# A change to a kernel

A Trainium2 kernel in raw Bass. Each change is traced through the code before it is run; then its result is given, and at the end why.

## The inputs

From the reference program:

~~~python
kernel_name = 'mk_vit_tower_cls_d2_tok_img256_r4_a3536b'
~~~

The reference program's inputs, by name, type and shape:

~~~text
x: float32 [32, 64, 64, 1]
cls_tok: float32 [1, 1, 64]
L0_tok_p_w: float32 [32, 3]
L0_tok_p_b: float32 [32]
L0_tok_fw: float32 [4, 2, 32, 32, 12, 12, 2]
L0_tok_w1_w: float32 [4, 32, 32]
L0_tok_w1_b: float32 [4, 32]
L0_tok_w2_w: float32 [4, 32, 32]
L0_tok_w2_b: float32 [4, 32]
L0_tok_q1_w: float32 [4, 32]
L0_tok_q1_b: float32 [4]
L0_tok_q2_w: float32 [1, 4]
L0_tok_q2_b: float32 [1]
L0_attn_Wq_comp: float32 [64, 64]
L0_attn_Wkv_comp: float32 [64, 64]
L0_attn_Wqc: float32 [64, 48]
L0_attn_Wqr: float32 [64, 16]
L0_attn_Wkc: float32 [64, 48]
L0_attn_Wkr: float32 [64, 16]
L0_attn_Wv: float32 [64, 64]
L0_ffn_attention_mask: float32 [8, 1, 1, 1024]
L0_ffn_wr: float32 [64, 1]
L0_ffn_br: float32 [1]
L0_ffn_w1: float32 [64, 256]
L0_ffn_b1: float32 [256]
L0_ffn_w2: float32 [256, 64]
L0_ffn_b2: float32 [64]
L1_ffn_Wq_pk: float32 [64, 512]
L1_ffn_pk_keys: float32 [2, 64, 8, 32]
L1_ffn_Wq: float32 [64, 512]
L1_ffn_keys_table: float32 [32768, 64]
L1_ffn_values_table: float32 [32768, 64]
L1_ffn_Wo: float32 [512, 64]
~~~

## The kernel

This version passes the check below. Parts that the changes do not touch are left out, as marked.

~~~python
from contextlib import ExitStack
import numpy as np
import concourse.bass as bass
# ... lines 4 to 9 stand in the diff
B = 32
S = 64
CH = 32
LAYERS = 4
KY = 12
KX = 24
NQ = 4
T = S + 1
PAIRS = B // 2
CHUNKS = 4
PPC = PAIRS // CHUNKS
BPC = B // CHUNKS
OG = CH // 4
YH = 2
# ... lines 24 to 106 left out
def grow(ap, axis, n):
    shape = list(ap.shape)
    return ap.unsqueeze(axis).to_broadcast(shape[:axis] + [n] + shape[axis:])
def wait_for(m, eng, sem, value):
    eng.wait_ge(sem, value)
    if not isinstance(value, int):
        eng.sem_inc(m["waits"], 1)
def spectrum_of_input(nc, io, m):
    with ExitStack() as ctx:
        def sb(name, shape):
            return ctx.enter_context(nc.sbuf_tensor(name, shape, F32))
        def sem(name):
            return ctx.enter_context(nc.semaphore(name))
# ... lines 120 to 128 left out
        base = sb("base", [67, YH, NQ, 32])
# ... lines 130 to 137 left out
        bank = [ctx.enter_context(nc.psum_tensor(f"prep_bank{i}", [128, 512], F32)) for i in range(2)]
        loads = sem("small_loads")
# ... lines 140 to 273 left out
HEADPART = PLAN_MIX + BLOCKS + PLAN_TURN
FULL, SHORT = 48, 32
TAIL = BLOCKS
ITEMS = HEADPART + CHUNKS * FULL + TAIL
ACT_ITEMS = (HEADPART + 1) // 2 + CHUNKS * FULL // 2
DVE_ITEMS = ITEMS - ACT_ITEMS
# ... lines 280 to 283 left out
def fourier_layers(nc, io, m):
    with ExitStack() as ctx:
        def sb(name, shape):
            return ctx.enter_context(nc.sbuf_tensor(name, shape, F32))
        def sem(name):
            return ctx.enter_context(nc.semaphore(name))
# ... lines 290 to 297 left out
        at = sb("act_t", [128, PPC, OG * 4, 2, KY])
# ... lines 299 to 303 left out
        bank = [ctx.enter_context(nc.psum_tensor(f"bank{i}", [128, 512], F32)) for i in range(8)]
# ... lines 305 to 309 left out
        ta = sem("ring_taken_by_act")
        td = sem("ring_taken_by_dve")
        dc_in = sem("dc_bias_added")
# ... lines 313 to 316 left out
        q_in = sem("head_added")
# ... lines 318 to 321 left out
        def C(name, rows=128):
# ... lines 323 to 329 stand in the diff
        def pe_layer(pe, l, last):
            f, a, d = bases(l)
            def taken(j, a=a, d=d):
                wait_for(m, pe, ta, a + by_act(j))
                if j > 0:
                    wait_for(m, pe, td, d + by_dve(j))
# ... lines 336 to 347 left out
            for blk in range(BLOCKS):
                for mem in range(2):
                    slot(j)
                    rows = slice(64 * mem, 64 * mem + 64)
# ... lines 352 to 357 left out
            for blk in range(BLOCKS):
                slot(j)
                taken(2 * blk + 1)
                ins = pe.matmul(ring[j % 4][:, 0:BN], w1[:, :], g[:, BN * blk:BN * blk + BN])
# ... lines 362 to 368 stand in the diff
                    for i in range(3):
# ... lines 370 to 386 left out
        def pe_chunk(pe, l, ch, last, size):
# ... lines 388 to 418 left out
            first = j
            def inv_y(k):
                slot(first + k)
# ... lines 422 to 428 stand in the diff
                if k + 2 < 2 * OG:
# ... lines 430 to 576 left out
        with nc.Block() as block:
# ... lines 578 to 597 left out
            def _(act):
                def copy(o, i):
# ... lines 600 to 605 stand in the diff
            @block.vector
            def _(dve):
                def relu(o, i):
# ... lines 609 to 621 stand in the diff
# ... lines 622 to 628 left out
        bank = [ctx.enter_context(nc.psum_tensor(f"tok{i}", [128, 512], F32)) for i in range(4)]
        loads = ctx.enter_context(nc.semaphore("head_loads"))
# ... lines 631 to 662 left out
TOK = B * T
# ... lines 664 to 699 left out
def tc(m, name, rows=None):
    c, r, w = TCOL[name]
    return m["tok_const"][0:rows or r, c:c + w]
class Chain:
    def __init__(self, eng, sem, base=0, m=None):
        self.eng, self.sem, self.base, self.n, self.m = eng, sem, base, 0, m
    def __call__(self, ins):
        self.n += 1
        ins.then_inc(self.sem, 1)
        self.eng.wait_ge(self.sem, self.base + self.n)
        if self.m:
            self.eng.sem_inc(self.m["waits"], 1)
def norm_sems(ctx, nc, name):
    return {k: ctx.enter_context(nc.semaphore(f"{name}_{k}")) for k in ("input", "squared", "spread", "rooted", "done", "chain")}
def norm_vector(dve, n, k, link, x, y, sq, s, centre=True):
# ... lines 715 to 722 left out
        dve.tensor_scalar(v, v, 1.0 / S, EPS, ALU.mult, ALU.add).then_inc(n["spread"], 1)
    else:
        dve.tensor_scalar(v, v, TINY, None, ALU.max).then_inc(n["spread"], 1)
# ... lines 726 to 738 left out
def turn_tokens(pe, ident, x, bank, full, n=0):
# ... lines 740 to 780 left out
    dve.tensor_reduce(z, probs, AX.X, ALU.add).then_inc(a["summed"], 1)
# ... lines 782 to 784 left out
    dve.tensor_tensor(probs, probs, grow(z, 2, T), ALU.mult).then_inc(a["probs"], 1)
# ... lines 786 to 799 left out
        def sb(name, shape):
            return ctx.enter_context(nc.sbuf_tensor("la_" + name, shape, F32))
        def sem(name):
            return ctx.enter_context(nc.semaphore("la_" + name))
        h, xn, sq, s, xt, probs, probs_t = (m[k] for k in ("h", "xn", "sq", "stats", "xt", "probs", "probs_t"))
# ... lines 805 to 810 left out
        bank = [ctx.enter_context(nc.psum_tensor(f"la_bank{i}", [128, 512], F32)) for i in range(8)]
        loads, wfull, wtaken, tfull, ttaken = sem("loads"), sem("wfull"), sem("wtaken"), sem("tfull"), sem("ttaken")
# ... lines 813 to 815 left out
        ident = tc(m, "ident")
# ... lines 817 to 888 left out
        def sb(name, shape):
            return ctx.enter_context(nc.sbuf_tensor("ff_" + name, shape, F32))
        def sem(name):
            return ctx.enter_context(nc.semaphore("ff_" + name))
        h, xn, sq, s, xt, probs = (m[k] for k in ("h", "xn", "sq", "stats", "xt", "probs"))
# ... lines 894 to 898 left out
        bank = [ctx.enter_context(nc.psum_tensor(f"ff_bank{i}", [128, 512], F32)) for i in range(8)]
        loads, tfull, ttaken, wide = sem("loads"), sem("tfull"), sem("ttaken"), sem("wide")
# ... lines 901 to 903 left out
        ident = tc(m, "ident")
# ... lines 905 to 972 left out
                link(dve.tensor_tensor(ties[:, :, :], probs[:, :, :], grow(tc(m, "ident")[0:T, 0:T], 1, B), ALU.mult))
                link(dve.tensor_reduce(own, ties[:, :, :], AX.X, ALU.add))
                link(dve.tensor_tensor(ties[:, :, :], probs[:, :, :], grow(own, 2, T), ALU.is_equal))
                link(dve.tensor_tensor(ties[:, :, :], ties[:, :, :], grow(tc(m, "before"), 1, B), ALU.mult))
# ... lines 977 to 988 left out
KT = (TOK + 127) // 128
CHN = TOK // 5
def similarity_attention(nc, io, m):
    with ExitStack() as ctx:
        def sb(name, shape):
            return ctx.enter_context(nc.sbuf_tensor("sa_" + name, shape, F32))
        def sem(name):
            return ctx.enter_context(nc.semaphore("sa_" + name))
        h, xn, sq, s = (m[k] for k in ("h", "xn", "sq", "stats"))
# ... lines 998 to 1003 left out
        bank = [ctx.enter_context(nc.psum_tensor(f"sa_bank{i}", [128, 512], F32)) for i in range(8)]
        tfull, ttaken, ffull, ftaken, zero = sem("tfull"), sem("ttaken"), sem("ffull"), sem("ftaken"), sem("zero")
        sfull, exped, afull, ataken, ofull, otaken = (sem(x) for x in ("sfull", "exped", "afull", "ataken", "ofull", "otaken"))
        n = norm_sems(ctx, nc, "sa_norm")
        ident = tc(m, "ident")
        REST = TOK - 128 * (KT - 1)
        with nc.Block() as block:
# ... lines 1011 to 1018 left out
            def _(pe):
# ... lines 1020 to 1029 left out
                with pe.Fori(0, 5) as c:
# ... lines 1031 to 1053 stand in the diff
                    ins.then_inc(ofull, 1)
            @block.scalar
            def _(act):
# ... lines 1057 to 1062 stand in the diff
                        act.activation(e[:, t % 3, :], bank[t % 3][:, 0:CHN], ACT.Exp).then_inc(exped, 1)
                norm_scalar(act, n, 3, sq[:, :, :], m["probs"][:, :, 0:S], s)
            @block.vector
            def _(dve):
                link = Chain(dve, n["chain"])
                norm_vector(dve, n, 1, link, h[:, :, :], xn[:, :, :], sq[:, :, :], s)
                dve.engine_nop().then_inc(n["input"], 1)
                norm_vector(dve, n, 2, link, xn[:, :, :], xn[:, :, :], sq[:, :, :], s, centre=False)
                dve.wait_ge(zero, 2)
                for g in range(3):
                    dve.wait_ge(ffull, g + 1)
                    k = min(8, KT - 8 * g)
# ... lines 1075 to 1080 stand in the diff
                for g, (b0, nb) in enumerate(GROUPS):
# ... lines 1082 to 1086 left out
                dve.scalar_tensor_tensor(out=sq[:, :, :], in0=xn[:, :, :], scalar=0.8, in1=att[:, :, 0:S],
                                         op0=ALU.mult, op1=ALU.add).then_inc(n["input"], 1)
                norm_vector(dve, n, 3, link, sq[:, :, :], sq[:, :, :], m["probs"][:, :, 0:S], s, centre=False)
                link(dve.tensor_tensor(h[:, :, :], h[:, :, :], sq[:, :, :], ALU.add))
HEADS = 8
KEYS = 64
# ... lines 1093 to 1099 stand in the diff
def memory_attention(nc, io, m):
    with ExitStack() as ctx:
        def sb(name, shape, dt=F32):
            return ctx.enter_context(nc.sbuf_tensor("me_" + name, shape, dt))
        def sem(name):
# ... lines 1105 to 1112 stand in the diff
        numbers = sb("numbers", [128, TOP])
        first_row = sb("first_row", [128, HEADS])
# ... lines 1115 to 1117 left out
        sim = sb("sim", [128, GROUPS_K, KEYS])
        rest = sb("rest", [128, GROUPS_K, KEYS])
# ... lines 1120 to 1131 stand in the diff
        rows = sb("rows", [128, HEADS, TOP], U32)
# ... lines 1133 to 1156 stand in the diff
        vo_full, vo_taken, s_full, s_taken = sem("vo_full"), sem("vo_taken"), sem("scores_full"), sem("scores_taken")
# ... lines 1158 to 1174 stand in the diff
                    ins = dve.match_replace(out=rest[0:R, g, :], in_to_replace=vals[0:R, g, a], in_values=sim[0:R, g, :], imm_value=NEG)
# ... lines 1176 to 1195 left out
            for g in range(HEADS):
                ins = dve.max(out=best[0:R, g, b], in_=pairs[0:R, g, :])
# ... lines 1198 to 1245 stand in the diff
                dve.tensor_tensor(probs[:, u0:u0 + nu, :], bank[ATT[g]][0:T, 0:T * nu].rearrange("p (u t) -> p u t", t=T),
                                  grow(tc(m, "causal"), 1, nu), ALU.add).then_inc(s_taken, 1)
            dve.wait_ge(s_taken, 3 * t + 3)
            dve.tensor_reduce(mx[:, :], probs[:, :, :], AX.X, ALU.max).then_inc(attending, 1)
            dve.wait_ge(attending, 3 * t + 1)
            dve.tensor_tensor(probs[:, :, :], probs[:, :, :], grow(mx[:, :], 2, T), ALU.subtract).then_inc(shifted, 1)
        def attend_b(dve, t):
# ... lines 1253 to 1257 left out
            dve.tensor_tensor(probs[:, :, :], probs[:, :, :], grow(z[:, :], 2, T), ALU.mult).then_inc(p_ready, 1)
        def attend_c(dve, t):
            dve.wait_ge(out_full, t + 1)
# ... lines 1261 to 1266 stand in the diff
                attend_a(dve, t - 1)
# ... lines 1268 to 1271 left out
            sum_rows(dve, t, 0, choose_next)
# ... lines 1273 to 1281 stand in the diff
            return bank[ATT[g]][0:T, T * i:T * i + T], (u0 + i) // 2, (u0 + i) % 2
        def tensor_scores(pe, t):
# ... lines 1284 to 1289 left out
            for g, (u0, nu) in enumerate(UNIT_BANKS):
                for i in range(nu):
                    o, hd, b = unit(g, u0, i)
                    ins = pe.matmul(o, qt[:, hd, T * b:T * b + T], kvt[0:S, hd, b, :])
                ins.then_inc(s_full, 1)
        def tensor_out(pe, t):
            wait_for(m, pe, p_ready, t + 1)
            for g, (u0, nu) in enumerate(UNIT_BANKS):
                for i in range(nu):
                    ins = pe.transpose(unit(g, u0, i)[0], probs[:, u0 + i, :], ident[0:T, 0:T])
# ... lines 1300 to 1331 stand in the diff
                           xt[:, bass.ds(2 * T * t, 2 * T)].rearrange("p (b t) -> p b t", b=2)[:, :, 0:S], ACT.Copy)\
               .then_inc(x_ready, 1)
        def copy_xq(act, t):
            act.wait_ge(q_full, 3 * t)
            act.activation(xq[:, :], xt[:, bass.ds(2 * T * t, 2 * T)], ACT.Copy).then_inc(xq_ready, 1)
        def copy_sim(act, u, R):
# ... lines 1338 to 1341 left out
            ins.then_inc(sim_ready, 1)
        def exp_weights(act, u, R):
            act.wait_ge(w_shifted, u + 1)
            act.activation(best[0:R], best[0:R], ACT.Exp).then_inc(w_exped, 1)
        def scalar_tile(act, t, ahead=True, choose_next=True, attend=True):
# ... lines 1347 to 1352 stand in the diff
                    act.activation(vo[:, 8 * i:8 * i + 8, :].rearrange("p u d -> p (u d)"), bank[KVB[i]][0:T, :], ACT.Copy).then_inc(vo_taken, 1)
            if ahead:
                copy_sim(act, t + 3, 128)
# ... lines 1356 to 1363 stand in the diff
                    act.activation(probs_t[:, u0:u0 + nu, :].rearrange("p u t -> p (u t)"), bank[ATT[g]][0:T, 0:T * nu], ACT.Copy)\
                       .then_inc(p_taken, 1)
            for g, (h0, nh) in enumerate(Q_BANKS):
# ... lines 1367 to 1411 stand in the diff
                wait_for(m, pe, ttaken, NG)
# ... lines 1413 to 1423 stand in the diff
                tensor_tile(pe, TILES - 2, ahead=False)
                tensor_tile(pe, TILES - 1, ahead=False)
                tensor_scores(pe, TILES - 1)
                tensor_out(pe, TILES - 1)
            @block.scalar
            def _(act):
                norm_scalar(act, n, 1, xn[:, :, :], sq[:, :, :], s)
                act.wait_ge(folded, GROUPS_K)
                for i in range(2):
                    act.activation(fold[:, 512 * i:512 * i + 512], bank[5 + i][0:S, :], ACT.Copy).then_inc(fold_taken, 1)
                take_turned(act, xt, bank, tfull, ttaken)
                act.wait_ge(ttaken, NG)
                act.activation(xtile[:, 0:B], xt[:, 0:TOK].rearrange("p (b t) -> p b t", t=T)[:, :, S], ACT.Copy).then_inc(x_ready, 1)
# ... lines 1437 to 1442 stand in the diff
                copy_sim(act, 2, 128)
# ... lines 1444 to 1449 stand in the diff
                scalar_tile(act, TILES - 2, ahead=False)
# ... lines 1451 to 1461 left out
            @block.vector
# ... lines 1463 to 1469 stand in the diff
                    r, c = slice(B * q, B * q + B), slice(4 * q, 4 * q + 4)
                    dve.tensor_copy(wts_cls[r], best[0:B, :, c])
# ... lines 1472 to 1478 stand in the diff
                post(dve, 1, 1)
# ... lines 1480 to 1490 stand in the diff
                vector_tile(dve, 0, attend=False)
# ... lines 1492 to 1500 left out
        def sb(name, shape):
            return ctx.enter_context(nc.sbuf_tensor(name, shape, F32))
# ... lines 1503 to 1520 left out
        m["xn"] = sb("xn", [T, B, S])
        m["sq"] = sb("sq", [T, B, S])
# ... lines 1523 to 1541 left out
def laid_out(i):
# ... lines 1543 to 1578 left out
    a["pk_k"] = f["L1_ffn_pk_keys"].transpose(3, 0, 2, 1).reshape(32, GROUPS_K, KEYS)
# ... lines 1580 to 1585 stand in the diff
    return {k: np.ascontiguousarray(v) for k, v in a.items()}
def kernel(**inputs):
# ... lines 1588 to 1591 left out
    io = {k: nc.dram_tensor("in_" + k, v.shape, mybir.dt.from_np(v.dtype), kind="ExternalInput").ap() for k, v in arrays.items()}
    out = nc.dram_tensor("out_h", (B, T, S), F32, kind="ExternalOutput").ap()
    program(nc, io, out)
    got = run_bass_kernel_spmd(nc, [{"in_" + k: v for k, v in arrays.items()}], core_ids=[0])
    return got.results[0]["out_h"]
~~~

## The check

Each version is built for the chip and then run in the instruction-level simulator with its race detector on. The run must end, and the outputs must be finite and agree with the reference within bounds. A version can fail by a data race, a semaphore race, a deadlock, NaN or inf, wrong values, a read of memory that it has not written, or a refusal by the build. The simulator fills memory that was never written with NaN and refuses most reads of bytes that still belong to an earlier tile. The race detector takes semaphore waits and drains, with what follows from them, as order. Queue order serves between TensorE's matmuls and transposes, except in the row-tile case below; on another engine it does not order a compute instruction's write after an earlier compute instruction's read, whatever the distance. It also counts as data races, when nothing orders them, two engines on one PSUM bank and 32-partition quadrant, reads included; two matmuls from different row tiles of one tiling mode into one bank and quadrant; and two Pool instructions in which different Q7 cores both read or both write the same 16 partitions, the cores being counted from each operand's start partition. A wait on an engine's compute instruction covers its earlier compute instructions. Most reads of SBUF or PSUM bytes last written under another tensor's name are refused, padding included.

## Change 1, to the kernel above

~~~diff
--- before.py
+++ after.py
@@ -4,6 +4,7 @@
 from concourse import mybir
 F32 = mybir.dt.float32
 U32 = mybir.dt.uint32
+BF16 = mybir.dt.bfloat16
 ALU = mybir.AluOpType
 ACT = mybir.ActivationFunctionType
 AX = mybir.AxisListType
@@ -323,7 +324,7 @@
             c, _, w = COL[name]
             return cst[0:rows, c:c + w]
         def bases(l):
-            return l * ITEMS, l * ACT_ITEMS, l * DVE_ITEMS
+            return l * ITEMS, l * ACT_ITEMS + 1, l * DVE_ITEMS + 1
         def chunk_bases(l, ch, size):
             f, a, d = bases(l)
             return f + HEADPART + ch * size, a + by_act(HEADPART - 1) + ch * (size // 2), d + by_dve(HEADPART - 1) + ch * (size // 2)
@@ -362,7 +363,7 @@
                 ins.then_inc(full, 1)
                 j += 1
             taken(j - 1)
-            wait_for(m, pe, dc_in, 2 * l + 1)
+            wait_for(m, pe, dc_in, 2 * l + 2)
             for p in range(PAIRS):
                 for half in range(2):
                     slot(j)
@@ -422,7 +423,7 @@
                 if k % 2 == 0:
                     taken(8 + k // 2)
                 pe.matmul(b(first + k)[:, :], C(f"inv_y{k % 2}", 96), zt[:, k // 2]).then_inc(full, 1)
-            wait_for(m, pe, q_in, 2 * n)
+            wait_for(m, pe, q_in, 2 * n + 1)
             inv_y(0)
             inv_y(1)
             for k in range(2 * OG):
@@ -600,6 +601,7 @@
                     return act.activation(o, i, ACT.Copy)
                 def relu(o, i):
                     return act.activation(o, i, ACT.Relu)
+                act.sem_inc(ta, 1)
                 with act.Fori(0, LAYERS - 1) as l:
                     take_layer(act, copy, relu, 0, l, False)
                 take_layer(act, copy, relu, 0, LAYERS - 1, True)
@@ -609,13 +611,15 @@
                     return dve.tensor_scalar(o, i, 0.0, None, ALU.max)
                 def small_weights(l):
                     at_l = bass.ds(l, 1)
-                    dve.wait_ge(dc_in, 2 * l)
+                    dve.wait_ge(dc_in, 2 * l + 1)
                     dve.tensor_copy(w1[:, :], m["mix1"][:, at_l, :].rearrange("p l o -> p (l o)"))
                     dve.tensor_copy(w2[:, :], m["mix2"][:, at_l, :].rearrange("p l o -> p (l o)"))
                     dve.tensor_scalar(dc[:, 0:1], m["dc1"][:, at_l], float(S), None, ALU.mult)
                     dve.tensor_scalar(dc[:, 1:2], m["dc2"][:, at_l], float(S), None, ALU.mult)
                     dve.tensor_tensor(hw[:, :, :], grow(C("eye32"), 1, OG * NQ),
                                       grow(m["head_w"][:, at_l, :].rearrange("p l c -> p (l c)"), 2, 32), ALU.mult).then_inc(ready, 1)
+                for start_at_one in (td, dc_in, q_in):
+                    dve.sem_inc(start_at_one, 1)
                 with dve.Fori(0, LAYERS - 1) as l:
                     small_weights(l)
                     take_layer(dve, dve.tensor_copy, relu, 1, l, False)
@@ -1031,23 +1035,23 @@
                     q = ft[:, bass.ds(c * CHN, CHN)]
                     def score(t):
                         if t >= 3:
-                            wait_for(m, pe, exped, c * KT + t - 2)
+                            wait_for(m, pe, exped, c * KT + t - 1)
                         elif t == 0:
-                            wait_for(m, pe, exped, c * KT)
+                            wait_for(m, pe, exped, c * KT + 1)
                         pe.matmul(bank[t % 3][:, 0:CHN], ft[:, 128 * t:128 * t + 128], q).then_inc(sfull, 1)
                     score(0)
                     score(1)
-                    wait_for(m, pe, ataken, c)
+                    wait_for(m, pe, ataken, c + 1)
                     for t in range(KT):
                         if t + 2 < KT:
                             score(t + 2)
-                        wait_for(m, pe, exped, c * KT + t + 1)
+                        wait_for(m, pe, exped, c * KT + t + 2)
                         ins = pe.matmul(bank[4][0:T, 0:CHN], ftok[:, t, :], e[:, t % 3, :], start=(t == 0), stop=(t == KT - 1))
                     ins.then_inc(afull, 1)
-                pe.wait_ge(ataken, 5)
+                pe.wait_ge(ataken, 6)
                 for g, (b0, nb) in enumerate(GROUPS):
                     if g == 1:
-                        pe.wait_ge(exped, 5 * KT)
+                        pe.wait_ge(exped, 5 * KT + 1)
                     for i in range(nb):
                         b = b0 + i
                         ins = pe.transpose(bank[g][0:T, T * i:T * i + T], att_t[:, T * b:T * b + T], ident[0:T, 0:T])
@@ -1057,6 +1061,7 @@
                 norm_scalar(act, n, 1, xn[:, :, :], sq[:, :, :], s)
                 norm_scalar(act, n, 2, xn[:, :, :], sq[:, :, :], s)
                 take_turned(act, ft, bank, tfull, ttaken)
+                act.sem_inc(exped, 1)
                 with act.Fori(0, 5) as c:
                     for t in range(KT):
                         act.wait_ge(sfull, c * KT + t + 1)
@@ -1075,6 +1080,7 @@
                     r = REST if g == 2 else 128
                     dve.tensor_copy(ftok[0:r, 8 * g:8 * g + k, 0:S], bank[g][0:r, 0:S * k].rearrange("p (t d) -> p t d", d=S))\
                        .then_inc(ftaken, 1)
+                dve.sem_inc(ataken, 1)
                 with dve.Fori(0, 5) as c:
                     dve.wait_ge(afull, c + 1)
                     dve.tensor_copy(att_t[:, bass.ds(c * CHN, CHN)], bank[4][0:T, 0:CHN]).then_inc(ataken, 1)
@@ -1093,7 +1099,12 @@
 TOP = 16
 GROUPS_K = 2 * HEADS
 TILES = B // 2
-SLOTS = 4
+DENSE = 3
+GH = HEADS - DENSE
+SUM_PARTS = ((0, 3), (3, GH))
+CHUNKS_K = KEYS ** 2 // 128
+BATCHES = CHUNKS_K // 4
+BIG = 1e4
 UNITS = 2 * HEADS
 UNIT_BANKS = ((0, 7), (7, 7), (14, 2))
 Q_BANKS = ((0, 3), (3, 3), (6, 2))
@@ -1105,8 +1116,6 @@
             return ctx.enter_context(nc.semaphore("me_" + name))
         h, xn, sq, s, xt = (m[k] for k in ("h", "xn", "sq", "stats", "xt"))
         ident = tc(m, "ident")
-        pkw = sb("pkw", [32, GROUPS_K, S])
-        pkk = sb("pkk", [32, GROUPS_K, KEYS])
         fold = sb("fold", [S, GROUPS_K * KEYS])
         wq = sb("wq", [S, HEADS, S])
         wo = sb("wo", [128, HEADS, S])
@@ -1120,12 +1129,13 @@
         vals = sb("vals", [128, GROUPS_K, TOP])
         pos = sb("pos", [128, GROUPS_K, TOP], U32)
         posf = sb("posf", [128, GROUPS_K, TOP])
-        pairs = sb("pairs", [128, HEADS, TOP * TOP])
+        work = sb("work", [128, HEADS * TOP * TOP])
+        pairs = work[:, :].rearrange("p (h c) -> p h c", h=HEADS)
         best = sb("best", [128, HEADS, TOP])
         cell = sb("cell", [128, HEADS, TOP], U32)
         half = sb("half", [128, 2, HEADS * TOP], U32)
         halff = sb("halff", [128, 2, HEADS * TOP])
-        hot = sb("hot", [128, HEADS * TOP, TOP])
+        hot = work[:, :].rearrange("p (k i) -> p k i", i=TOP)
         picked = sb("picked", [128, 2, HEADS * TOP])
         total = sb("total", [128, HEADS])
         rows_next = sb("rows_next", [128, HEADS, TOP], U32)
@@ -1133,24 +1143,47 @@
         wts = sb("wts", [128, HEADS, TOP])
         rows_cls = sb("rows_cls", [128, HEADS, TOP // 4], U32)
         wts_cls = sb("wts_cls", [128, HEADS, TOP // 4])
-        got = sb("got", [128, SLOTS, TOP, 128])
-        prod = sb("prod", [128, TOP, 128])
+        got = sb("got", [128, GH, TOP, 128])
+        spread32 = got[:, 0:2].rearrange("p s j c -> p (s j c)")
+        pk = got[0:32, 2].rearrange("p j c -> p (j c)").rearrange("p (w g k) -> p w g k", w=2, g=GROUPS_K)
+        prod = work[:, :].rearrange("p (j c) -> p j c", c=128)
+        tab = sb("tab", [128, DENSE, CHUNKS_K, 128])
+        spread = sb("spread", [128, CHUNKS_K, 128], BF16)
+        minus = sb("minus", [128, 128], BF16)
+        keys64 = sb("keys64", [128, KEYS])
+        ranks = sb("ranks", [128, DENSE, 2, TOP])
+        threshold = sb("threshold", [128, 1])
+        below = sb("below", [128, DENSE, 2, KEYS])
+        steps = sb("steps", [128, DENSE, 2, KEYS])
+        inv_z = sb("inv_z", [128, DENSE])
+        left = sb("left", [128, DENSE * 128])
+        split = [sb(f"split{i}", [128, DENSE * 128], BF16) for i in range(3)]
+        steps_t = sb("steps_t", [128, DENSE * 128], BF16)
+        penalty = sb("penalty", [128, 2, 512], BF16)
+        wt = sb("wt", [128, 2, 512])
         kv = sb("kv", [128, HEADS, 128])
         kvt = sb("kvt", [128, HEADS, 2, T])
         kvt_cls = sb("kvt_cls", [128, HEADS, B])
         qt = sb("qt", [S, HEADS, 2 * T])
         vo = sb("vo", [T, UNITS, S])
-        probs = sb("probs", [T, UNITS, T])
-        probs_t = sb("probs_t", [T, UNITS, T])
+        probs, probs_t = (m[k][:, :, :].rearrange("p b d -> p (b d)")[:, 0:UNITS * T].rearrange("p (u t) -> p u t", t=T)
+                          for k in ("sq", "xn"))
         mx, z = sb("mx", [T, UNITS]), sb("z", [T, UNITS])
         bank = [ctx.enter_context(nc.psum_tensor(f"me_bank{i}", [128, 512], F32)) for i in range(8)]
-        SIM, KVB, ATT, OUT = (0, 1), (2, 3), (4, 5, 6), 7
+        SIM = KVB = (0, 1)
+        DS, ATT, OUT = (2, 3), (4, 5, 6), 7
         loads, tfull, ttaken, folded, fold_taken = (sem(x) for x in ("loads", "tfull", "ttaken", "folded", "fold_taken"))
         x_ready, sim_full, sim_ready, sim_used = (sem(x) for x in ("x_ready", "sim_full", "sim_ready", "sim_used"))
         w_shifted, w_exped, posted = sem("w_shifted"), sem("w_exped"), sem("rows_posted")
         slot_free, summed = sem("slot_free"), sem("summed")
-        gathered = [sem(f"gathered{i}") for i in range(SLOTS)]
+        gathered = [sem(f"gathered{i}") for i in range(GH)]
         cls_posted, cls_gathered, cls_summed = sem("cls_posted"), sem("cls_gathered"), sem("cls_summed")
+        spread_made, tab_loaded = sem("spread_made"), sem("table_loaded")
+        LOADS = 9 + DENSE
+        dense_ready, dense_turned, top_part, rest1, mid_part, low_part = (sem(x) for x in (
+            "dense_ready", "dense_turned", "top_part", "rest1", "mid_part", "low_part"))
+        marks_full, penalty_made, ds_full, wt_made, dense_summed, dense_taken = (sem(x) for x in (
+            "marks_full", "penalty_made", "dense_scores_full", "wt_made", "dense_summed", "dense_taken"))
         cls_turned, cls_taken = sem("cls_turned"), sem("cls_taken")
         kv_turned, kvt_ready = sem("kv_turned"), sem("kvt_ready")
         xq_ready, q_full, q_taken = sem("xq_ready"), sem("q_full"), sem("q_taken")
@@ -1158,17 +1191,25 @@
         shifted, exped, p_ready, p_turned, p_taken = (sem(x) for x in ("shifted", "exped", "probs", "probs_turned", "probs_taken"))
         out_full, out_added = sem("out_full"), sem("out_added")
         n = norm_sems(ctx, nc, "me_norm")
-        chosen = sem("choice_steps")
+        chosen_cls, chosen = sem("class_choice_steps"), sem("choice_steps")
         attending = sem("attend_steps")
-        CHOICE = 20
+        CHOICE = 27
         def choose(dve, u, R, part):
-            link = Chain(dve, chosen, u * CHOICE + (0 if part == 1 else 3), m)
+            cls = R == B
+            G = HEADS if cls else GH
+            before = 0 if part == 1 else 3
+            link = Chain(dve, chosen_cls, before) if cls else Chain(dve, chosen, (u - 1) * CHOICE + before, m)
             a, b = slice(0, 8), slice(8, TOP)
             if part == 1:
                 wait_for(m, dve, sim_ready, u + 1)
                 for g in range(GROUPS_K):
                     ins = dve.max(out=vals[0:R, g, a], in_=sim[0:R, g, :])
                 link(ins)
+                if not cls:
+                    wait_for(m, dve, dense_turned, u)
+                    for i in range(2):
+                        g = slice(HEADS * i + GH, HEADS * i + HEADS)
+                        dve.tensor_tensor(below[:, :, i, :], sim[:, g, :], grow(vals[:, g, 0], 2, KEYS), ALU.subtract)
                 for g in range(GROUPS_K):
                     dve.max_index(out=pos[0:R, g, a], in_max=vals[0:R, g, a], in_values=sim[0:R, g, :])
                 for g in range(GROUPS_K):
@@ -1198,48 +1239,127 @@
             link(ins)
             for g in range(HEADS):
                 dve.max_index(out=cell[0:R, g, b], in_max=best[0:R, g, b], in_values=pairs[0:R, g, :])
-            dve.tensor_copy(total[0:R, :], best[0:R, :, 0]).then_inc(chosen, 1)
-            link.n += 1
-            wait_for(m, dve, chosen, link.base + link.n)
+            link(dve.tensor_copy(total[0:R, :], best[0:R, :, 0]))
             dve.tensor_tensor(best[0:R], best[0:R], grow(total[0:R, :], 2, TOP), ALU.subtract).then_inc(w_shifted, 1)
             c = cell[0:R].rearrange("p h k -> p (h k)")
             dve.tensor_scalar(half[0:R, 0, :], c, 4, None, ALU.logical_shift_right)
             dve.tensor_scalar(half[0:R, 1, :], c, TOP - 1, None, ALU.bitwise_and)
             link(dve.tensor_copy(posf[0:R], pos[0:R]))
             link(dve.tensor_copy(halff[0:R], half[0:R]))
+            iota = numbers[0:R, :]
             for i in range(2):
-                link(dve.tensor_tensor(hot[0:R], grow(halff[0:R, i, :], 2, TOP), grow(numbers[0:R, :], 1, HEADS * TOP), ALU.is_equal))
-                hot4 = hot[0:R].rearrange("p (h k) i -> p h k i", h=HEADS)
-                link(dve.tensor_tensor(hot4, hot4, grow(posf[0:R, HEADS * i:HEADS * i + HEADS, :], 2, TOP), ALU.mult))
-                link(dve.tensor_reduce(picked[0:R, i, :], hot[0:R], AX.X, ALU.add))
-            p0 = picked[0:R, 0, :]
-            dve.wait_ge(w_exped, u + 1)
+                H = HEADS if i == 0 else G
+                marks = hot[0:R, 0:H * TOP, :]
+                link(dve.tensor_tensor(marks, grow(halff[0:R, i, 0:H * TOP], 2, TOP), grow(iota, 1, H * TOP), ALU.is_equal))
+                if i == 0 and not cls:
+                    link(dve.tensor_reduce(ranks[:, :, 0, :], hot[:, GH * TOP:, :].rearrange("p (h k) i -> p h i k", h=DENSE), AX.X, ALU.add))
+                marks = hot[0:R, 0:G * TOP, :]
+                marks4 = marks.rearrange("p (h k) i -> p h k i", h=G)
+                link(dve.tensor_tensor(marks4, marks4, grow(posf[0:R, HEADS * i:HEADS * i + G, :], 2, TOP), ALU.mult))
+                link(dve.tensor_reduce(picked[0:R, i, 0:G * TOP], marks, AX.X, ALU.add))
+            if not cls:
+                places = work[:, :].rearrange("p (i n k) -> p i n k", i=2, n=KEYS)
+                numbered = grow(grow(keys64[:, :], 1, 2), 3, TOP)
+                for d in range(DENSE):
+                    at = posf[:, :, :].rearrange("p (i h) k -> p i h k", i=2)[:, :, GH + d, :]
+                    link(dve.tensor_tensor(places, grow(at, 2, KEYS), numbered, ALU.is_equal))
+                    link(dve.tensor_tensor(places, places, grow(ranks[:, d], 2, KEYS), ALU.mult))
+                    dve.tensor_reduce(steps[:, d], places, AX.X, ALU.add).then_inc(dense_ready, 1)
+                    wait_for(m, dve, dense_ready, DENSE * (u - 1) + d + 1)
+            p0 = picked[0:R, 0, 0:G * TOP]
+            wait_for(m, dve, w_exped, u + 1)
             dve.tensor_reduce(total[0:R, :], best[0:R], AX.X, ALU.add)
-            link(dve.scalar_tensor_tensor(out=p0, in0=picked[0:R, 1, :], scalar=float(KEYS), in1=p0, op0=ALU.mult, op1=ALU.add))
+            link(dve.scalar_tensor_tensor(out=p0, in0=picked[0:R, 1, 0:G * TOP], scalar=float(KEYS), in1=p0, op0=ALU.mult, op1=ALU.add))
             dve.reciprocal(total[0:R, :], total[0:R, :])
-            p0h = p0.rearrange("p (h k) -> p h k", h=HEADS)
-            link(dve.tensor_tensor(rows_next[0:R], p0h, grow(first_row[0:R, :], 2, TOP), ALU.add))
-            dve.tensor_tensor(best[0:R], best[0:R], grow(total[0:R, :], 2, TOP), ALU.mult).then_inc(chosen, 1)
-            link.n += 1
-            dve.wait_ge(chosen, link.base + link.n)
-            assert 3 + link.n == CHOICE, link.n
+            link(dve.tensor_tensor(rows_next[0:R, 0:G, :], p0.rearrange("p (h k) -> p h k", h=G), grow(first_row[0:R, 0:G], 2, TOP), ALU.add))
+            link(dve.tensor_tensor(best[0:R], best[0:R], grow(total[0:R, :], 2, TOP), ALU.mult))
+            assert cls or 3 + link.n == CHOICE, 3 + link.n
         def post(dve, u, f):
-            hs = slice(HEADS // 2 * f, HEADS // 2 * f + HEADS // 2)
+            hs = slice(*SUM_PARTS[f])
             dve.tensor_copy(wts[:, hs, :], best[:, hs, :])
+            if f == 1:
+                dve.tensor_copy(inv_z[:, :], total[:, GH:])
             dve.tensor_copy(rows[:, hs, :], rows_next[:, hs, :]).then_inc(posted, 1)
         def sum_rows(dve, t, f, post_next):
             if f == 0:
                 dve.wait_ge(kv_turned, 2 * t)
-            for i in range(HEADS // 2):
-                hd = HEADS // 2 * f + i
-                dve.wait_ge(gathered[i], 16 * TOP * (2 * t + f + 1))
-                dve.tensor_tensor(prod[:, :, :], got[:, i], grow(wts[:, hd, :], 2, 128), ALU.mult).then_inc(slot_free, 1)
-                dve.wait_ge(slot_free, SLOTS + 8 * t + hd + 1)
-                dve.tensor_reduce(kv[:, hd, :], prod[:, :, :].rearrange("p j c -> p c j"), AX.X, ALU.add).then_inc(summed, 1)
-                dve.wait_ge(summed, 8 * t + hd + 1)
+            for hd in range(*SUM_PARTS[f]):
+                dve.wait_ge(gathered[hd], 16 * TOP * (t + 1))
+                dve.tensor_tensor(prod, got[:, hd], grow(wts[:, hd, :], 2, 128), ALU.mult).then_inc(slot_free, 1)
+                dve.wait_ge(slot_free, GH + GH * t + hd + 1)
+                dve.tensor_reduce(kv[:, hd, :], prod.rearrange("p j c -> p c j"), AX.X, ALU.add).then_inc(summed, 1)
+                dve.wait_ge(summed, GH * t + hd + 1)
             if post_next:
+                if f == 1:
+                    dve.wait_ge(dense_taken, DENSE * t + DENSE)
                 post(dve, t + 2, f)
                 dve.wait_ge(posted, 2 * t + 2 + f + 1)
+        def dense_turn(pe, t):
+            wait_for(m, pe, dense_ready, DENSE * t + DENSE)
+            for k, x in enumerate((below, steps)):
+                for d in range(DENSE):
+                    ins = pe.transpose(bank[DS[k]][:, 128 * d:128 * d + 128], x[:, d].rearrange("p i k -> p (i k)"), ident[:, :])
+            ins.then_inc(dense_turned, 1)
+        def split_scalar(act, t):
+            D = DENSE * 128
+            act.wait_ge(dense_turned, t + 2)
+            act.activation(split[0][:, :], bank[DS[0]][:, 0:D], ACT.Copy).then_inc(top_part, 1)
+            act.activation(steps_t[:, :], bank[DS[1]][:, 0:D], ACT.Copy)
+            act.wait_ge(rest1, t + 1)
+            act.activation(split[1][:, :], left[:, :], ACT.Copy).then_inc(mid_part, 1)
+        def split_vector(dve, t):
+            dve.wait_ge(top_part, t + 1)
+            dve.tensor_tensor(left[:, :], bank[DS[0]][:, 0:DENSE * 128], split[0][:, :], ALU.subtract).then_inc(rest1, 1)
+            dve.wait_ge(mid_part, t + 1)
+            dve.tensor_tensor(split[2][:, :], left[:, :], split[1][:, :], ALU.subtract).then_inc(low_part, 1)
+        def dense_tensor(pe, t, d):
+            first = (DENSE * t + d) * BATCHES
+            tokens = slice(128 * d, 128 * d + 128)
+            def marks(b):
+                if b >= 2:
+                    wait_for(m, pe, penalty_made, first + b - 1)
+                for i in range(4):
+                    ins = pe.matmul(bank[SIM[b % 2]][:, 128 * i:128 * i + 128], spread[:, 4 * b + i, :], steps_t[:, tokens])
+                ins.then_inc(marks_full, 1)
+            def scores(b):
+                if b >= 2:
+                    wait_for(m, pe, wt_made, first + b - 1)
+                for i in range(4):
+                    for k in range(3):
+                        pe.matmul(bank[DS[b % 2]][:, 128 * i:128 * i + 128], spread[:, 4 * b + i, :], split[k][:, tokens],
+                                  start=(i == 0 and k == 0), stop=False)
+            marks(0)
+            if d == 0:
+                wait_for(m, pe, low_part, t + 1)
+            scores(0)
+            for b in range(BATCHES):
+                if b + 1 < BATCHES:
+                    marks(b + 1)
+                wait_for(m, pe, penalty_made, first + b + 1)
+                pe.matmul(bank[DS[b % 2]][:, :], minus[:, :], penalty[:, b % 2], start=False, stop=True).then_inc(ds_full, 1)
+                if b + 1 < BATCHES:
+                    scores(b + 1)
+                wait_for(m, pe, wt_made, first + b + 1)
+                for i in range(4):
+                    ins = pe.matmul(bank[OUT][:, 128 + 128 * d:256 + 128 * d], wt[:, b % 2, 128 * i:128 * i + 128], tab[:, d, 4 * b + i, :],
+                                    start=(b == 0 and i == 0), stop=(b == BATCHES - 1 and i == 3))
+                ins.then_inc(dense_summed, 1)
+        def dense_scalar(act, t, d):
+            first = (DENSE * t + d) * BATCHES
+            def penal(b):
+                act.wait_ge(marks_full, first + b + 1)
+                act.activation(penalty[:, b % 2], bank[SIM[b % 2]][:, :], ACT.Relu, bias=threshold[:, 0:1], scale=-BIG).then_inc(penalty_made, 1)
+            penal(0)
+            for b in range(BATCHES):
+                if b + 1 < BATCHES:
+                    penal(b + 1)
+                act.wait_ge(ds_full, first + b + 1)
+                if b >= 2:
+                    act.wait_ge(dense_summed, first + b - 1)
+                act.activation(wt[:, b % 2], bank[DS[b % 2]][:, :], ACT.Exp).then_inc(wt_made, 1)
+            act.wait_ge(dense_summed, first + BATCHES)
+            act.activation(kv[:, GH + d, :], bank[OUT][:, 128 + 128 * d:256 + 128 * d], ACT.Copy, scale=inv_z[:, d:d + 1])\
+               .then_inc(dense_taken, 1)
         def attend_a(dve, t):
             for g, (u0, nu) in enumerate(UNIT_BANKS):
                 dve.wait_ge(s_full, 3 * t + g + 1)
@@ -1261,6 +1381,7 @@
             hb = h[:, bass.ds(2 * t, 2), :]
             dve.tensor_tensor(hb, bank[OUT][0:T, 0:2 * S].rearrange("p (b d) -> p b d", d=S), hb, ALU.add).then_inc(out_added, 1)
         def vector_tile(dve, t, choose_next=True, attend=True):
+            split_vector(dve, t)
             if choose_next:
                 choose(dve, t + 2, 128, 1)
             if attend:
@@ -1273,9 +1394,12 @@
             if attend:
                 attend_c(dve, t - 1)
             sum_rows(dve, t, 1, choose_next)
-        def similarities(pe, u, R):
+        def similarities(pe, u, R, after_values=False):
             wait_for(m, pe, x_ready, u + 1)
-            wait_for(m, pe, sim_ready, u)
+            if after_values:
+                wait_for(m, pe, vo_taken, 2 * u - 6)
+            else:
+                wait_for(m, pe, sim_ready, u)
             pe.matmul(bank[SIM[0]][0:R, :], xtile[:, 0:R], fold[:, 0:512])
             pe.matmul(bank[SIM[1]][0:R, :], xtile[:, 0:R], fold[:, 512:1024]).then_inc(sim_full, 1)
         def unit(g, u0, i):
@@ -1300,32 +1424,42 @@
                 ins.then_inc(p_turned, 1)
             wait_for(m, pe, p_taken, 3 * t + 3)
             wait_for(m, pe, vo_taken, 2 * t + 2)
-            wait_for(m, pe, out_added, t)
+            wait_for(m, pe, out_added, t + 1)
             for b in range(2):
                 for hd in range(HEADS):
                     ins = pe.matmul(bank[OUT][0:T, S * b:S * b + S], probs_t[:, 2 * hd + b, :], vo[:, 2 * hd + b, :],
                                     start=(hd == 0), stop=(hd == HEADS - 1))
             ins.then_inc(out_full, 1)
-        def queries_and_rows(pe, t):
+        def queries(pe, t):
             wait_for(m, pe, xq_ready, t + 1)
             for g, (h0, nh) in enumerate(Q_BANKS):
                 for i in range(nh):
                     ins = pe.matmul(bank[ATT[g]][0:S, 2 * T * i:2 * T * i + 2 * T], wq[:, h0 + i, :], xq[:, :])
                 ins.then_inc(q_full, 1)
-            wait_for(m, pe, vo_taken, 2 * t)
+        def turn_kv(pe, t):
             for f in range(2):
-                wait_for(m, pe, summed, 8 * t + 4 * f + 4)
+                wait_for(m, pe, summed, GH * t + min(4 * f + 4, GH))
+                if f == 1:
+                    wait_for(m, pe, dense_taken, DENSE * t + DENSE)
                 for i in range(4):
                     ins = pe.transpose(bank[KVB[f]][:, 128 * i:128 * i + 128], kv[:, 4 * f + i, :], ident[:, :])
                 ins.then_inc(kv_turned, 1)
         def tensor_tile(pe, t, ahead=True, attend=True):
+            dense_turn(pe, t)
             if attend:
                 tensor_scores(pe, t - 1)
             if ahead:
-                similarities(pe, t + 3, 128)
+                similarities(pe, t + 3, 128, attend)
+                wait_for(m, pe, sim_ready, t + 4)
+            elif attend:
+                wait_for(m, pe, vo_taken, 2 * t)
+            dense_tensor(pe, t, 0)
+            dense_tensor(pe, t, 1)
             if attend:
                 tensor_out(pe, t - 1)
-            queries_and_rows(pe, t)
+            queries(pe, t)
+            dense_tensor(pe, t, 2)
+            turn_kv(pe, t)
         def copy_x(act, t):
             act.wait_ge(sim_full, t + 1)
             act.activation(xtile[:, :].rearrange("p (b t) -> p b t", b=2),
@@ -1347,6 +1481,7 @@
             if ahead:
                 copy_x(act, t + 2)
             copy_xq(act, t)
+            split_scalar(act, t)
             if attend:
                 for i in range(2):
                     act.wait_ge(vo_full, 2 * (t - 1) + i + 1)
@@ -1356,8 +1491,10 @@
             if attend:
                 act.wait_ge(shifted, t)
                 act.activation(probs[:, :, :], probs[:, :, :], ACT.Exp).then_inc(exped, 1)
+            dense_scalar(act, t, 0)
             if choose_next:
                 exp_weights(act, t + 2, 128)
+            dense_scalar(act, t, 1)
             if attend:
                 for g, (u0, nu) in enumerate(UNIT_BANKS):
                     act.wait_ge(p_turned, 3 * (t - 1) + g + 1)
@@ -1367,45 +1504,58 @@
                 act.wait_ge(q_full, 3 * t + g + 1)
                 act.activation(qt[:, h0:h0 + nh, :].rearrange("p h t -> p (h t)"), bank[ATT[g]][0:S, 0:2 * T * nh], ACT.Copy,
                                scale=S ** -0.5).then_inc(q_taken, 1)
+            dense_scalar(act, t, 2)
             for f in range(2):
                 hs = slice(4 * f, 4 * f + 4)
                 act.wait_ge(kv_turned, 2 * t + f + 1)
                 act.activation(kvt[:, hs, :, 0:S], bank[KVB[f]][:, :].rearrange("p (h b t) -> p h b t", h=4, b=2), ACT.Copy)
                 act.activation(kvt[:, hs, :, S], kvt_cls[:, hs, bass.ds(2 * t, 2)], ACT.Copy).then_inc(kvt_ready, 1)
         def gather(pool, t):
-            for hd in range(HEADS):
-                if hd % 4 == 0:
-                    wait_for(m, pool, posted, 2 * t + hd // 4 + 1)
-                wait_for(m, pool, slot_free, 8 * t + hd + 1)
+            for hd in range(GH):
+                if hd in (0, SUM_PARTS[1][0]):
+                    wait_for(m, pool, posted, 2 * t + (1 if hd == 0 else 2))
+                wait_for(m, pool, slot_free, GH * t + hd + 1)
                 for j in range(TOP):
-                    pool.indirect_dma_start(got[:, hd % SLOTS, j, :], None, io["table"],
-                                            bass.IndirectOffsetOnAxis(rows[:, hd, j:j + 1], 0)).then_inc(gathered[hd % SLOTS], 16)
+                    pool.indirect_dma_start(got[:, hd, j, :], None, io["table"],
+                                            bass.IndirectOffsetOnAxis(rows[:, hd, j:j + 1], 0)).then_inc(gathered[hd], 16)
         with nc.Block() as block:
             @block.sync
             def _(sp):
-                sp.dma_start(pkw[:, :, :], io["pk_w"]).then_inc(loads, 16)
-                sp.dma_start(pkk[:, :, :], io["pk_k"]).then_inc(loads, 16)
+                sp.dma_start(pk[:, 0], io["pk_w"]).then_inc(loads, 16)
+                sp.dma_start(pk[:, 1], io["pk_k"]).then_inc(loads, 16)
+                sp.dma_start(spread32, io["spread"]).then_inc(loads, 16)
+                sp.dma_start(keys64[:, :], io["keys64"].partition_broadcast(128).rearrange("p a b -> p (a b)")).then_inc(loads, 16)
+                for d in range(DENSE):
+                    sp.dma_start(ranks[:, d, 1, :], io["second_rank"].partition_broadcast(128).rearrange("p a b -> p (a b)")).then_inc(loads, 16)
                 sp.dma_start(wq[:, :, :], io["me_wq"]).then_inc(loads, 16)
                 sp.dma_start(wo[S:128, :, :], io["me_wo"]).then_inc(loads, 16)
                 sp.dma_start(numbers[:, :], io["numbers"].partition_broadcast(128).rearrange("p a b -> p (a b)")).then_inc(loads, 16)
                 sp.dma_start(first_row[:, :], io["first_row"].partition_broadcast(128).rearrange("p a b -> p (a b)")).then_inc(loads, 16)
                 sp.dma_start(eye32[:, :], io["eye32"]).then_inc(loads, 16)
-                sp.wait_ge(loads, 7 * 16)
+                for d in range(DENSE):
+                    r = KEYS ** 2 * (GH + d)
+                    sp.dma_start(tab[:, d], io["table"][r:r + KEYS ** 2, :].rearrange("(c r) k -> r c k", r=128)).then_inc(tab_loaded, 16)
+                sp.wait_ge(loads, LOADS * 16)
+                sp.wait_ge(tab_loaded, DENSE * 16)
             @block.gpsimd
             def _(pool):
+                pool.memset(threshold[:, :], BIG * (TOP + 0.5)).then_inc(spread_made, 1)
                 wait_for(m, pool, cls_posted, 1)
                 for hd in range(HEADS):
                     for j in range(TOP // 4):
                         k = TOP // 4 * hd + j
-                        pool.indirect_dma_start(got[:, 2 + k // TOP, k % TOP, :], None, io["table"],
+                        pool.indirect_dma_start(got[:, 3 + k // TOP, k % TOP, :], None, io["table"],
                                                 bass.IndirectOffsetOnAxis(rows_cls[:, hd, j:j + 1], 0)).then_inc(cls_gathered, 16)
+                pool.wait_ge(folded, GROUPS_K)
+                pool.wait_ge(spread_made, 2)
                 with pool.Fori(0, TILES) as t:
                     gather(pool, t)
             @block.tensor
             def _(pe):
-                wait_for(m, pe, loads, 7 * 16)
+                pe.sem_inc(dense_turned, 1)
+                wait_for(m, pe, loads, LOADS * 16)
                 for g in range(GROUPS_K):
-                    pe.matmul(bank[5 + g // 8][0:S, KEYS * (g % 8):KEYS * (g % 8) + KEYS], pkw[:, g, :], pkk[:, g, :]).then_inc(folded, 1)
+                    pe.matmul(bank[5 + g // 8][0:S, KEYS * (g % 8):KEYS * (g % 8) + KEYS], pk[:, 0, g, :], pk[:, 1, g, :]).then_inc(folded, 1)
                 wait_for(m, pe, n["done"], 1)
                 turn_tokens(pe, ident, xn, bank, tfull)
                 wait_for(m, pe, fold_taken, 2)
@@ -1413,11 +1563,13 @@
                 similarities(pe, 0, B)
                 similarities(pe, 1, 128)
                 similarities(pe, 2, 128)
+                wait_for(m, pe, sim_ready, 3)
                 wait_for(m, pe, cls_summed, 2)
                 for hd in range(HEADS):
                     ins = pe.matmul(bank[KVB[0]][:, B * hd:B * hd + B], kv[:, hd, :], eye32[:, :])
                 ins.then_inc(cls_turned, 1)
                 wait_for(m, pe, cls_taken, 1)
+                pe.wait_ge(tab_loaded, DENSE * 16)
                 tensor_tile(pe, 0, attend=False)
                 with pe.Fori(1, TILES - 2) as t:
                     tensor_tile(pe, t)
@@ -1437,6 +1589,8 @@
                 copy_sim(act, 0, B)
                 copy_x(act, 0)
                 copy_sim(act, 1, 128)
+                act.activation(minus[:, :], ident[:, :], ACT.Copy, scale=-1.0)
+                act.activation(spread[:, :, :].rearrange("p c r -> p (c r)"), spread32, ACT.Copy).then_inc(spread_made, 1)
                 exp_weights(act, 0, B)
                 copy_x(act, 1)
                 exp_weights(act, 1, 128)
@@ -1444,6 +1598,7 @@
                 act.wait_ge(cls_turned, 1)
                 act.activation(kvt_cls[:, :, :].rearrange("p h b -> p (h b)"), bank[KVB[0]][:, 0:B * HEADS], ACT.Copy).then_inc(cls_taken, 1)
                 act.wait_ge(cls_taken, 1)
+                act.wait_ge(spread_made, 2)
                 scalar_tile(act, 0, attend=False)
                 with act.Fori(1, TILES - 2) as t:
                     scalar_tile(act, t)
@@ -1463,7 +1618,8 @@
             def _(dve):
                 link = Chain(dve, n["chain"])
                 norm_vector(dve, n, 1, link, h[:, :, :], xn[:, :, :], sq[:, :, :], s)
-                dve.wait_ge(loads, 7 * 16)
+                dve.wait_ge(loads, LOADS * 16)
+                dve.sem_inc(out_added, 1)
                 choose(dve, 0, B, 1)
                 choose(dve, 0, B, 2)
                 for q in range(4):
@@ -1472,7 +1628,7 @@
                     ins = dve.tensor_copy(rows_cls[r], rows_next[0:B, :, c])
                 ins.then_inc(cls_posted, 1)
                 dve.wait_ge(cls_posted, 1)
-                dve.engine_nop().then_inc(slot_free, 2)
+                dve.engine_nop().then_inc(slot_free, 3)
                 choose(dve, 1, 128, 1)
                 choose(dve, 1, 128, 2)
                 post(dve, 1, 0)
@@ -1480,11 +1636,11 @@
                 dve.wait_ge(cls_gathered, 2 * 16 * TOP)
                 for i in range(2):
                     hs = slice(4 * i, 4 * i + 4)
-                    dve.tensor_tensor(prod[:, :, :].rearrange("p (h j) c -> p h j c", h=4),
-                                      got[:, 2 + i].rearrange("p (h j) c -> p h j c", h=4), grow(wts_cls[:, hs, :], 3, 128), ALU.mult)\
+                    dve.tensor_tensor(prod.rearrange("p (h j) c -> p h j c", h=4),
+                                      got[:, 3 + i].rearrange("p (h j) c -> p h j c", h=4), grow(wts_cls[:, hs, :], 3, 128), ALU.mult)\
                        .then_inc(slot_free, 1)
-                    dve.wait_ge(slot_free, 3 + i)
-                    dve.tensor_reduce(kv[:, hs, :], prod[:, :, :].rearrange("p (h j) c -> p h c j", h=4), AX.X, ALU.add).then_inc(cls_summed, 1)
+                    dve.wait_ge(slot_free, 4 + i)
+                    dve.tensor_reduce(kv[:, hs, :], prod.rearrange("p (h j) c -> p h c j", h=4), AX.X, ALU.add).then_inc(cls_summed, 1)
                     dve.wait_ge(cls_summed, i + 1)
                 dve.wait_ge(posted, 2)
                 dve.wait_ge(cls_turned, 1)
@@ -1580,6 +1736,11 @@
     a["table"] = np.concatenate([f["L1_ffn_keys_table"], f["L1_ffn_values_table"]], 1)
     a["me_wq"] = f["L1_ffn_Wq"].reshape(S, HEADS, S)
     a["me_wo"] = f["L1_ffn_Wo"].reshape(HEADS, S, S).transpose(1, 0, 2)
+    i1, i0 = np.divmod(np.arange(KEYS ** 2), KEYS)
+    meet = np.arange(KEYS)[:, None]
+    a["spread"] = np.concatenate([meet == i0, meet == i1]).astype(np.float32)
+    a["keys64"] = np.arange(KEYS, dtype=np.float32)[None]
+    a["second_rank"] = TOP - np.arange(TOP, dtype=np.float32)[None]
     a["numbers"] = np.arange(TOP, dtype=np.float32)[None]
     a["first_row"] = np.arange(HEADS, dtype=np.float32)[None] * KEYS ** 2
     a["eye32"] = np.tile(np.eye(B, dtype=np.float32), (4, 1))
~~~

### Trace

1. Hunks in order.
- BF16 is added.
- Fourier layer: `ta`, `td`, `dc_in` and `q_in` each start at one, and waits rise by one.
- Similarity attention: `exped` and `ataken` start at one in the same way.
- Constants: DENSE=3, GH=5, SUM_PARTS, BATCHES=8.
- Buffers: `pkw`/`pkk` move into `got[0:32, 2]`. `pairs`, `hot` and `prod` become views of `work`. `got` has 5 slots. `tab`, `spread`, `minus`, `steps`, `split`, `penalty` and `wt` are new. `probs` and `probs_t` become views of `sq` and `xn`.
- Banks: SIM = KVB = (0,1), DS = (2,3), ATT = (4,5,6), OUT = 7.
- `choose`, `post` and `sum_rows` are reworked; `dense_*`, `split_*` and `turn_kv` are new.
- Pool, sync, setup and host arrays follow.

2. Shifted semaphores. With `exped` starting at 1, `score(3)` at c=0 waits `c * KT + t - 1` = 2, meaning one exp done, as before. The closing waits 6 and `5 * KT + 1` match. In the Fourier part `bases` shifts a and d. Lines of `take_layer` are left out, so only the printed waits can be counted, and they agree.

3. Views. `spread32` is 2·16·128 = 4096 floats and `spread` is 32·128 = 4096. `pk` is 2048 = 2·16·64. `work` is 2048 floats, and `places` needs 2·64·16 = 2048. `probs` needs 16·65 = 1040 of 2048. All fit. The SBUF total cannot be formed because many sizes are left out.

4. Loads: two `pk`, `spread32`, `keys64`, three `ranks`, then five more make 12 = `9 + DENSE`. Could a gather overwrite `pk` or `spread32` too soon? Class gathers use slots 3 and 4. The pool then waits `folded` at 16 and `spread_made` at 2, the latter needing both its own memset and ACT's copy. Slots 0 to 2 are therefore safe.

5. CHOICE. The old 20 included 12 printed counts after the cell search, leaving 8 elsewhere (3 of part 1, 5 of part 2). The new printed ones are 1+2+4+3+6+3 = 19, and 19+8 = 27. The assert holds. For u=1 the base is 0, while the class choice has its own semaphore.

6. `slot_free`: the nop gives 3 and the class products give 4 and 5. `gather(0)` waits 1..5, with slot 3 needing 4, which is the product that read `got[3]`. For t=1, hd=0 it waits 6, and `sum_rows(0,0)` gives 6. `gathered[hd]` is 256(t+1), one slot per head.

7. `dense_turned` starts at 1. `choose(1)` waits 1. `choose(t+2)` waits t+2, reached after `dense_turn(t)`, so `below` and `steps` are not overwritten early. `dense_turn(t)` waits `3t+3` on `dense_ready`, given by `choose(t+1)`. At t=0 this is 3, from the setup choice.

8. Does `marks(0)` read `steps_t` before ACT wrote it, since the `low_part` wait comes after it? With ahead, PE first waits `sim_ready, t + 4`, and `copy_sim(t+3)` follows `split_scalar` on ACT. Without ahead, `vo_taken, 2 * t` also comes from a later ACT copy. That is ordered, and the same waits cover `spread` and `minus`.

9. Banks 0 and 1. `similarities(t+3)` waits `vo_taken` at 2(t+3)-6 = 2t. The marks follow the `sim_ready` wait, and `turn_kv` follows the last `penalty_made` wait. Banks 2 and 3: DVE reads bank 2 after `top_part` while ACT reads bank 3. PE's `scores(0)` waits `low_part`, which covers both (`steps_t` through `mid_part`). `scores(b)` then waits `wt_made`.

10. Accumulation. `scores` sets start only at i=0, k=0. The Trainium skill's page on PSUM says such a matmul clears the bits of the bank over its quadrants, so the other columns overwrite first and then add. Bank 7's groups in `dense_tensor` run one after another over the tiles. The threshold also works: 16.5·BIG minus BIG·(count + 16 - rank) is positive exactly when rank ≥ count.

11. Deadlock? DVE in `sum_rows(t,1)` waits `dense_taken` at 3t+3 only after `summed` reaches 5t+5. PE reaches `dense_tensor(t,2)` before `turn_kv`, and it needs only ACT and an earlier DVE `p_ready`. `turn_kv` waits `summed` at 5t+4 and then 5t+5, both given before the DVE wait. `inv_z` is rewritten after `dense_taken`, and ACT reads it after `rest1`. No cycle is seen.

12. Bank 7 now has two uses. `tensor_out` writes columns 0..127, and DVE's `attend_c` reads `bank[OUT][0:T, 0:2 * S]`. `dense_tensor` writes columns 128 up to 511 of the same bank on all quadrants. ACT reads those columns in its `kv` copy.
- d=0 copy against the d=1 writes: PE waits a later `wt_made`. Ordered.
- d=1 copy against `tensor_out`: the `p_taken` wait comes from a later ACT copy. Ordered.

13. Then t=1 in `tensor_tile`: `tensor_out(pe, 0)` ends with `then_inc(out_full, 1)`, next `queries(pe, 1)`, next `dense_tensor(pe, 1, 2)`. DVE runs `attend_c(dve, 0)` on `out_full` ≥ 1, reads bank 7 and only then raises `out_added` to 2. Does PE wait for that before its d=2 matmuls into `bank[OUT][:, 384:512]`? `queries` waits `xq_ready`, given by ACT at the tile's start. `dense_tensor` waits `penalty_made` and `wt_made`, both from ACT. The only `out_added` wait is in `tensor_out`: tile 1's call waits 1, met by the initial increment, and the next waits 2, after tile 1's dense work.

14. Could ACT carry the order? Its last waits on DVE in the tile are `shifted` and `w_shifted`, both given before `attend_c`, which stands after `sum_rows(t,0)`. `dense_scalar(act,1,2)` waits only on PE semaphores. DVE's own `dense_taken` wait comes after `attend_c`, in `sum_rows(t,1)`, so it does not hold the read back or make PE wait for it. Nothing orders the DVE read against the PE writes. ACT's d=2 `kv` read of bank 7 is unordered with it too.

15. The columns are disjoint, but the Trainium skill's PSUM page states that two engines on one bank and 32-partition quadrant collide whatever the addresses, reads against reads included. The read covers partitions 0..64 and the matmuls write all 128, so quadrants 0 to 2 are shared.

16. Forecast: the counts and views close. The first fault expected is a PSUM data race on bank 7 at tile 1, DVE's `attend_c` read against PE's third dense head. The values themselves would probably be right, and no earlier certain fault was found.

Verdict before the run: it fails with a data race (chance of passing: 7 in 100).

### Result

The version failed with a data race.

~~~text
PsumBankConflict: PSUM bank conflict (core 0): DVE READ(me_bank7) and the earlier PE WRITE(me_bank7) both use PSUM bank 7, partitions 0-31, and nothing orders them: the earlier instruction is PE instruction #5408 and engine DVE is only synchronized with PE instructions through #5363.
Prior Instruction I-6542 :  PE Matmult out=[dt.float32@me_bank7_set+384:[[512, 128], [1, 128]]] in=[dt.float32@me_tab_set+8576:[[12288, 128], [1, 128]], dt.float32@me_wt_set+384:[[1024, 128], [1, 128]]] start_tensor_calc=False stop_tensor_calc=False tile_size=(128, 128) tile_position=(0, 0)  update:S[me_dense_summed]++1
Current Instruction I-10032 : DVE TensorTensor out=[dt.float32@h_set:R[DVE_tmp_10039][[2048, 65], [1, 128]]] in=[dt.float32@me_bank7_set:[[512, 65], [1, 128]], dt.float32@h_set:R[DVE_tmp_10039][[2048, 65], [1, 128]]] op=AluOpType.add  update:S[me_out_added]++1
~~~

## Trying a fix

Steps 13 to 15 found this fault. `me_bank7_set+384` in I-6542 is the third dense head's column range, written by PE #5408; I-10032 is `attend_c`'s read, with DVE ordered only through PE #5363. A repair can make PE wait for that read's `out_added` before `dense_tensor(pe, t, 2)`.

~~~diff
--- before.py
+++ after.py
@@ -1459,4 +1459,5 @@
                 tensor_out(pe, t - 1)
             queries(pe, t)
+            wait_for(m, pe, out_added, t + 1)
             dense_tensor(pe, t, 2)
             turn_kv(pe, t)
~~~

`out_added` starts at 1, and `attend_c(dve, t - 1)` brings it to t + 1, so the wait closes the read against PE's writes and, through `dense_summed`, against ACT's last `kv` copy. Tile 0 passes at once. DVE reaches `attend_c` after `sum_rows(t, 0)`, which needs nothing from the third dense head, so no cycle appears. The remaining risk is a later fault in left-out lines or in the values. Chance of passing: 84 in 100.

The patched version passed the check.

The run confirms that PE's wait on `out_added` orders `attend_c`'s read before the third dense head, and no later fault appeared; the patched version was not run on a chip. This cures the fault. Standing before `dense_tensor(pe, t, 2)`, the wait also holds back that head's `marks` and first `scores`, which do not touch bank 7, giving up their overlap with the read. A wait before the head's first `tab` matmul would keep it.

## Why change 1 failed

The deciding rule is the check's and the Trainium skill's PSUM page's: two engines on one bank and quadrant conflict even at disjoint columns. Before the change, PE's next write to bank 7 after `attend_c`'s read was the next `tensor_out`, whose own `out_added` wait covered it. If the accesses overlap in time, the PSUM page reports an error and wrong reads on a chip; not run there.

The trace in hindsight. Steps 13 and 14 decided it, naming the exact pair; step 15 gave the right rule. The `out_added` values 1 and 2 recount correctly, as does 12 in step 4.

Step 11 is false in "it needs only ACT and an earlier DVE `p_ready`": to reach `dense_tensor(t,2)`, PE also passes `dense_ready`, `low_part` and `out_added`, all raised by DVE. These are given earlier, so its finding of no cycle stands.

Step 14's second pair, ACT's third `kv` copy against the same DVE read, was not reported; in the patched version it is ordered through `out_added` and `dense_summed`. Step 14 also leans on the partly unprinted `vector_tile`. The passing run settles the deadlock and value doubts for the simulator.

To carry over. When a change puts a new accumulation into free columns of a PSUM bank already in use, list every other engine's access to that bank and quadrant, and find for each an order against the new writes and the new reads. Either the new access waits for the other engine's access, or that access waits for the new one. A wait for the old access that stands only after the new writes gives neither.
